# A change to a kernel

A Trainium2 kernel in Tile for eight cores. Each change is traced through the code before it is run; then its result is given, and at the end why.

## The inputs

From the reference program:

~~~python
kernel_name = 'mk_seq_postln_d1_jaxref_r8_13f5da'
~~~

The reference program's inputs, by name, type and shape, before any split over the cores:

~~~text
L0_attn_hidden_states: bfloat16 [2, 512, 512]
L0_attn_w_in: bfloat16 [1284, 512]
L0_attn_conv_w: bfloat16 [768, 4]
L0_attn_conv_b: bfloat16 [768]
L0_attn_A_log: bfloat16 [4]
L0_attn_D: bfloat16 [4]
L0_attn_dt_bias: bfloat16 [4]
L0_attn_w_out: bfloat16 [512, 512]
L0_attn_ln1_w: bfloat16 [512]
L0_attn_ln2_w: bfloat16 [512]
L0_attn_gate_w: bfloat16 [1792, 512]
L0_attn_up_w: bfloat16 [1792, 512]
L0_attn_down_w: bfloat16 [512, 1792]
L0_ffn_w_gate: bfloat16 [8, 170, 64]
L0_ffn_w_up: bfloat16 [8, 170, 64]
L0_ffn_w_down: bfloat16 [8, 64, 170]
~~~

## The kernel

This version passes the check below.

~~~python
from contextlib import ExitStack
import numpy as np
import concourse.bass as bass
import concourse.tile as tile
from concourse import mybir
from concourse.libnrt import ArmIdentity
from concourse.replica_groups import get_dma_mask_from_physical
F32 = mybir.dt.float32
BF16 = mybir.dt.bfloat16
ALU = mybir.AluOpType
ACT = mybir.ActivationFunctionType
EPS = 1e-5
_TRIPLES = [(1, 2, 3), (1, 4, 5), (1, 7, 6), (2, 4, 6), (2, 5, 7), (3, 4, 7), (3, 6, 5)]
def _oct_signs():
    s = np.zeros((8, 8, 8))
    s[0, 0, 0] = 1.0
    for i in range(1, 8):
        s[0, i, i] = 1.0
        s[i, 0, i] = 1.0
        s[i, i, 0] = -1.0
    for a, b, c in _TRIPLES:
        for x, y, z in ((a, b, c), (b, c, a), (c, a, b)):
            s[x, y, z] = 1.0
            s[y, x, z] = -1.0
    return [[int(s[i ^ k, i, k]) for k in range(8)] for i in range(8)]
SIGN = _oct_signs()
ARRIVALS = (1, 2, 4, 3, 5, 6, 7)
SG = ((1, 1), (1, -1), (-1, 1), (-1, -1))
def input_shard_spec():
    return {}
def kernel(tc, ins, outs):
    nc = tc.nc
    P = "L0_attn_"
    ins = {k: v[tuple(slice(None) for _ in v.shape)] for k, v in ins.items()}
    out_d = outs[0][:, :, :].flatten_outer_dims()
    x_d = ins[P + "hidden_states"].flatten_outer_dims()
    w_in = ins[P + "w_in"]
    HV = (slice(0, 256), slice(256, 512))
    with (
        nc.allow_low_precision(reason="bf16 operands, f32 accumulation"),
        nc.allow_non_contiguous_dma(reason="small parameter vectors"),
        tc.sbuf_pool(name="w", bufs=1) as wp,
        tc.sbuf_pool(name="act", bufs=1) as ap,
        tc.psum_pool(name="ps", bufs=8) as pp,
        ExitStack() as ctx,
    ):
        def ps(name, dt=F32):
            return pp.tile([128, 512 if dt == F32 else 1024], dt, name=name, tag="b")
        def mm(out, lhsT, rhs, start, stop, **kw):
            nc.tensor.matmul(out, lhsT=lhsT, rhs=rhs, start=start, stop=stop, **kw)
        def ts(out, in0, s1, op0=ALU.mult, s2=None, op1=None, eng=None):
            kw = {} if op1 is None else {"op1": op1}
            (eng or nc.vector).tensor_scalar(out=out, in0=in0, scalar1=s1, scalar2=s2, op0=op0, **kw)
        def tt(out, in0, in1, op, eng=None):
            (eng or nc.vector).tensor_tensor(out=out, in0=in0, in1=in1, op=op)
        def rsqrt(out, a, b):
            tt(out, a, b, ALU.add, eng=nc.gpsimd)
            tt(out, out, nhalf[:], ALU.pow, eng=nc.gpsimd)
        def stt(out, in0, scalar, in1, op0, op1, **kw):
            nc.vector.scalar_tensor_tensor(out=out, in0=in0, scalar=scalar, in1=in1, op0=op0, op1=op1, **kw)
        def act(out, in_, func, **kw):
            nc.scalar.activation(out=out, in_=in_, func=func, **kw)
        ctx.enter_context(tc.manual_schedule(engines={
            mybir.EngineType.PE, mybir.EngineType.Activation, mybir.EngineType.DVE, mybir.EngineType.Pool,
            mybir.EngineType.SP}))
        LNEXP = "natural_log_exp_and_others"
        nc.scalar.preload_act_table_set(LNEXP)
        wbx = wp.tile([128, 4, 256], BF16, name="wbx")
        xs = [ap.tile([128, 512], BF16, name=f"x{s}") for s in range(4)]
        for arm in tc.SwitchCoreId([mybir.EngineType.Activation, mybir.EngineType.Pool], n=128):
            for s, eng in ((3, nc.scalar), (1, nc.gpsimd), (2, nc.scalar), (0, nc.gpsimd)):
                chunk = (arm.logical + s + 5) % 8
                eng.dma_start(out=xs[s][:], in_=x_d[chunk * 128:chunk * 128 + 128, :])
        ones = wp.tile([128, 128], BF16, name="ones")
        nc.vector.memset(ones[:], 1.0)
        par = {n: wp.tile([128, w], BF16, name="par" + n) for n, w in (("c", 512), ("1", 128), ("d", 512), ("2", 128), ("h", 12))}
        for n in ("1", "d", "c", "2", "h"):
            nc.vector.memset(par[n][:], 0.0)
        heat = wp.tile([128, 512], BF16, name="heat")
        nc.vector.memset(heat[:], 0.0)
        def warm(n, cols=512):
            heatp = ps("heatp")
            for _ in range(n):
                mm(heatp[:, 0:cols], ones[:], heat[:, 0:cols], True, True)
        ident = wp.tile([128, 128], BF16, name="ident")
        nc.gpsimd.affine_select(out=ident[:], in_=ones[:], pattern=[[-1, 128]], compare_op=ALU.is_equal,
                                fill=0.0, base=0, channel_multiplier=1)
        cw = wp.tile([128, 6, 4], BF16, name="cw")
        cb = wp.tile([128, 768], BF16, name="cb")
        half1 = wp.tile([128, 128], BF16, name="half1")
        hp = wp.tile([128, 3, 4], F32, name="hp")
        nc.vector.memset(half1[:], 0.5)
        nc.vector.memset(cb[:], 0.0)
        later = wp.tile([128, 128], BF16, name="later")
        tri = wp.tile([128, 128], BF16, name="tri")
        nc.gpsimd.dma_start(out=par["d"][0:4, :], in_=w_in[1280:1284, :])
        nc.gpsimd.dma_start(out=par["h"][0:1, 0:4], in_=ins[P + "dt_bias"].unsqueeze(0))
        og = wp.tile([80, 17, 64], BF16, name="og")
        ou = wp.tile([80, 17, 64], BF16, name="ou")
        od = wp.tile([128, 4, 170], BF16, name="od")
        def load_up(t, n, part, eng):
            rr = (slice(0, 9), slice(9, 17))[part]
            eng.dma_start(out=t[:, rr, :], in_=ins[n].rearrange("j (g r) d -> (j g) r d", r=17)[:, rr, :])
        def load_down(lo, eng):
            eng.dma_start(out=od[:, lo:lo + 2, :],
                                in_=ins["L0_ffn_w_down"].rearrange("k (q r) d -> (k q) r d", r=4)[:, lo:lo + 2, :])
        load_up(og, "L0_ffn_w_gate", 0, nc.scalar)
        nc.gpsimd.dma_start(out=par["h"][0:1, 4:8], in_=ins[P + "A_log"].unsqueeze(0))
        nc.gpsimd.dma_start(out=par["h"][0:1, 8:12], in_=ins[P + "D"].unsqueeze(0))
        load_up(og, "L0_ffn_w_gate", 1, nc.gpsimd)
        nc.gpsimd.dma_start(out=cb[0:1, :], in_=ins[P + "conv_b"].unsqueeze(0))
        nc.gpsimd.dma_start(out=par["2"][0:4, :], in_=ins[P + "ln2_w"].rearrange("(k p) -> k p", p=128))
        nc.gpsimd.affine_select(out=later[:], in_=ones[:], pattern=[[-1, 128]], compare_op=ALU.is_gt,
                                fill=0.0, base=0, channel_multiplier=1)
        nc.gpsimd.affine_select(out=tri[:], in_=ones[:], pattern=[[1, 128]], compare_op=ALU.is_ge,
                                fill=0.0, base=0, channel_multiplier=-1)
        diag = wp.tile([128, 24, 128], BF16, name="diag")
        cwf = cw[:].rearrange("p g j -> p (g j)")
        def diags(lo, hi):
            nc.gpsimd.affine_select(
                out=diag[:, lo:hi, :], in_=cwf[:, lo:hi].unsqueeze(2).to_broadcast([128, hi - lo, 128]),
                pattern=[[0, hi - lo], [-1, 128]], compare_op=ALU.is_equal, fill=0.0, base=0, channel_multiplier=1)
        wdt = wp.tile([128, 4, 4], BF16, name="wdt")
        wc = wp.tile([128, 4, 512], BF16, name="wc")
        wz = wp.tile([128, 4, 512], BF16, name="wz")
        wo = wp.tile([128, 4, 512], BF16, name="wo")
        nc.sync.dma_start(out=par["1"][0:4, :], in_=ins[P + "ln1_w"].rearrange("(k p) -> k p", p=128))
        nc.sync.dma_start_transpose(out=wbx[:], in_=w_in[512:768, :])
        nc.sync.dma_start(out=par["c"][0:6, :], in_=ins[P + "conv_w"].rearrange("(g p) j -> g (p j)", p=128))
        nc.sync.dma_start_transpose(out=wc[:], in_=w_in[768:1280, :])
        nc.sync.dma_start_transpose(out=wz[:], in_=w_in[0:512, :])
        nc.sync.dma_start_transpose(out=wo[:], in_=ins[P + "w_out"][:, :])
        GR = [(0, 4), (4, 3), (7, 4), (11, 3)]
        wg = [wp.tile([128, 4, 896], BF16, name=f"wg{i}") for i in range(2)]
        wu = wp.tile([128, 4, 1792], BF16, name="wu")
        wdq = []
        WD = (7, 5, 2)
        wd = [wp.tile([128, n, 512], BF16, name=f"wd{i}") for i, n in enumerate(WD)]
        for i in range(2):
            nc.sync.dma_start_transpose(out=wg[i][:], in_=ins[P + "gate_w"][i * 896:(i + 1) * 896, :])
        nc.sync.dma_start_transpose(out=wu[:], in_=ins[P + "up_w"][:, :])
        for i, c0 in enumerate((0, 7 * 128, 12 * 128)):
            nc.sync.dma_start_transpose(out=wd[i][:], in_=ins[P + "down_w"][:, c0:c0 + WD[i] * 128])
        for t, n in zip(wd, WD):
            wdq += [t[:, m, :] for m in range(n)]
        pv = nc.vector.partition_id()
        steps = wp.tile([128, 7], F32, name="steps")
        nc.vector.memset(steps[:, 0:3], 0.0)
        nc.vector.memset(steps[:, 3:7], 1.0)
        mask = wp.tile([128, 4], F32, name="mask")
        nc.vector.tensor_copy(out=mask[:], in_=steps[:, bass.ds(pv % 4, 4)])
        eps1 = wp.tile([128, 1], F32, name="eps1")
        nc.vector.memset(eps1[:], EPS)
        every = ap.tile([128, 8, 512], BF16, name="every")
        sums = ap.tile([128, 5], F32, name="sums")
        nc.vector.memset(sums[:], 0.0)
        negm = wp.tile([128, 128], BF16, name="negm")
        nc.vector.memset(negm[:], -1.0 / 512)
        onesf = wp.tile([128, 128], F32, name="onesf")
        nc.vector.memset(onesf[:], 1.0)
        sgn = wp.tile([128, 2], F32, name="sgn")
        nc.vector.memset(sgn[0:64, 0:1], 1.0)
        nc.vector.memset(sgn[64:128, 0:1], -1.0)
        nc.vector.memset(sgn[0:64, 1:2], -1.0)
        nc.vector.memset(sgn[64:128, 1:2], 1.0)
        xpre = ap.tile([128, 515], BF16, name="xpre")
        bpre = ap.tile([128, 515], BF16, name="bpre")
        cpre = ap.tile([128, 4, 131], BF16, name="cpre")
        nc.vector.memset(xpre[:, 0:3], 0.0)
        nc.vector.memset(bpre[:, 0:3], 0.0)
        Am = ap.tile([128, 8, 128], BF16, name="Am")
        Ar = ap.tile([128, 4, 128], BF16, name="Ar")
        odp = wp.tile([128, 4, 256], BF16, name="odp")
        ss = ap.tile([128, 4], F32, name="ss")
        r1 = ap.tile([128, 4], F32, name="r1")
        junk = ap.tile([128, 512], F32, name="junk")
        junkv = ap.tile([128, 512], BF16, name="junkv")
        dg = wp.tile([128, 4, 128], BF16, name="dg")
        xtp = {s: ps("xt_ps", BF16) for s in (1, 2)}
        own = ps("own_ps")
        xtp[0] = ps("xt_ps", BF16)
        warm(3)
        mones = wp.tile([128, 3, 128], BF16, name="mones")
        for s in range(3):
            ts(mones[:, s, :], ones[:], mask[:, s:s + 1])
        ln1f = wp.tile([128, 4], F32, name="ln1f")
        xT = ap.tile([128, 4, 515], BF16, name="xT")
        OWN = slice(387, 515)
        r3 = ap.tile([128, 1], F32, name="r3")
        nc.vector.memset(r1[:, 3:4], 1.0)
        def square(s):
            act(junk[:], xs[s][:], ACT.Square, accum_out=ss[:, s:s + 1])
        def rscale(out, lo, hi):
            act(out, ss[:, lo:hi], ACT.Ln, scale=1.0 / 512, bias=eps1[:])
            act(out, out, ACT.Exp, scale=-0.5)
        def plain_t(s):
            for k in range(4):
                nc.tensor.transpose(xtp[s][:, k * 128:(k + 1) * 128], xs[s][:, k * 128:(k + 1) * 128], ident[:])
        def by_ln1(out, in_):
            tt(out, in_, ln1f[:].unsqueeze(2).to_broadcast([128, 4, out.shape[2]]), ALU.mult)
        def evac(s):
            by_ln1(xT[:, :, s * 128:s * 128 + 128], xtp[s][:, 0:512].rearrange("p (k t) -> p k t", t=128))
        def project(s):
            rows = slice(s * 128, (s + 1) * 128)
            for g, t in ((0, xp), (1, bp)):
                for k in range(4):
                    mm(t[:, rows], wbx[:, k, g * 128:(g + 1) * 128],
                       xT[:, k, OWN if s == 3 else rows], k == 0, k == 3)
        square(3)
        rscale(r3[:], 3, 4)
        square(2)
        wdp = ps("wdp")
        mm(wdp[:, 16:20], par["1"][:], ident[:, 0:4], True, True)
        nc.vector.tensor_copy(out=ln1f[:], in_=wdp[:, 16:20])
        plain_t(1)
        evac(1)
        ts(dg[:, 3, :], ident[:], r3[:])
        warm(1, 256)
        plain_t(2)
        evac(2)
        nc.vector.tensor_copy(out=xT[:, :, 384:387], in_=xT[:, :, 381:384])
        plain_t(0)
        evac(0)
        for k in range(4):
            mm(own[:, k * 128:(k + 1) * 128], xs[3][:, k * 128:(k + 1) * 128], dg[:, 3, :], True, True)
        dtp = ps("dtp")
        xp, bp = ps("xp"), ps("bp")
        project(1)
        by_ln1(xT[:, :, OWN], own[:].rearrange("p (k t) -> p k t", t=128))
        cr = par["c"][:].rearrange("g (p j) -> g j p", j=4)
        for j in range(4):
            mm(wdp[:, 24 + j * 6:30 + j * 6], cr[:, j, :], ident[:, 0:6], True, True)
        for k in range(4):
            mm(wdp[:, k * 4:k * 4 + 4], par["d"][:, k * 128:(k + 1) * 128], ident[:, 0:4], True, True)
        square(1)
        square(0)
        nc.scalar.copy(out=wdt[:].rearrange("p k h -> p (k h)"), in_=wdp[:, 0:16])
        act(cw[:].rearrange("p g j -> p j g"), wdp[:, 24:48].rearrange("p (j g) -> p j g", j=4), ACT.Copy, scale=0.5)
        project(2)
        rscale(r1[:, 0:3], 0, 3)
        def dt_proj(s):
            for k in range(4):
                mm(dtp[:, s * 4:s * 4 + 4], xT[:, k, OWN if s == 3 else slice(s * 128, s * 128 + 128)], wdt[:, k, :], k == 0, k == 3)
        project(0)
        for s in range(3):
            dt_proj(s)
        project(3)
        dt_proj(3)
        act(dg[:, 0, :], ident[:], ACT.Copy, scale=r1[:, 0:1])
        for s in (1, 2):
            ts(dg[:, s, :], ident[:], r1[:, s:s + 1])
        nc.vector.memset(odp[:], 0.0)
        mm(wdp[:, 48:60], ones[:], par["h"][:], True, True)
        nc.scalar.copy(out=hp[:].rearrange("p n h -> p (n h)"), in_=wdp[:, 48:60])
        negA = wp.tile([128, 4], F32, name="negA")
        act(negA[:], hp[:, 1, :], ACT.Exp)
        load_up(ou, "L0_ffn_w_up", 0, nc.gpsimd)
        diags(0, 8)
        load_up(ou, "L0_ffn_w_up", 1, nc.gpsimd)
        diags(8, 16)
        nc.scalar.copy(out=xpre[:, 387:515], in_=xp[:, 384:512])
        nc.scalar.copy(out=bpre[:, 387:515], in_=bp[:, 384:512])
        rbp = ps("rbp")
        rb = ap.tile([128, 384], BF16, name="rb")
        v = ap.tile([128, 4, 4], F32, name="v")
        nv = ap.tile([128, 4, 4], F32, name="nv")
        dt = ap.tile([128, 4, 4], F32, name="dt")
        dtm = ap.tile([128, 4, 4], F32, name="dtm")
        a = ap.tile([128, 4, 4], F32, name="a")
        nA = wp.tile([128, 4, 4], F32, name="nA")
        ab = ap.tile([128, 16], BF16, name="ab")
        alo = ap.tile([128, 16], BF16, name="alo")
        af = a[:].rearrange("p s h -> p (s h)")
        tt(v[:], dtp[:, 0:16].rearrange("p (s h) -> p s h", s=4), r1[:].unsqueeze(2).to_broadcast([128, 4, 4]), ALU.mult)
        tt(v[:], v[:], hp[:, 0, :].unsqueeze(1).to_broadcast([128, 4, 4]), ALU.add)
        stt(nv[:], v[:], -1.0, v[:], ALU.mult, ALU.min)
        stt(nA[:], mask[:].unsqueeze(2).to_broadcast([128, 4, 4]), -1.0, negA[:].unsqueeze(1).to_broadcast([128, 4, 4]),
            ALU.mult, ALU.mult)
        for s in range(3):
            mm(rbp[:, s * 128:(s + 1) * 128], mones[:, s, :], dg[:, s, :], True, True)
        nc.scalar.copy(out=rb[:], in_=rbp[:, 0:384])
        cps = [ps("c_ps") for hh in range(2)]
        for hh in range(2):
            for h in range(2):
                for k in range(4):
                    hd_ = hh * 2 + h
                    mm(cps[hh][:, h * 131:(h + 1) * 131], wc[:, k, hd_ * 128:(hd_ + 1) * 128], xT[:, k, 384:515], k == 0, k == 3)
        tt(xpre[:, 3:387], xp[:, 0:384], rb[:], ALU.mult)
        act(nv[:], nv[:], ACT.Exp)
        act(nv[:], nv[:], ACT.Ln, bias=1.0)
        nc.scalar.preload_act_table_set("exp_and_others")
        stt(dt[:], v[:], 0.0, nv[:], ALU.max, ALU.add)
        tt(a[:], dt[:], nA[:], ALU.mult)
        aU = [ap.tile([128, 4, 128], BF16, name=f"aU{i}") for i in range(2)]
        nc.vector.tensor_copy(out=ab[:], in_=af)
        tt(alo[:], af, ab[:], ALU.subtract)
        for i, t in enumerate((ab, alo)):
            nc.gpsimd.affine_select(
                out=aU[i][:], in_=t[:, 12:16].unsqueeze(2).to_broadcast([128, 4, 128]),
                pattern=[[0, 4], [1, 128]], compare_op=ALU.is_ge, fill=0.0, base=0, channel_multiplier=-1)
        diags(16, 24)
        load_down(0, nc.gpsimd)
        dI = wp.tile([128, 4, 128], BF16, name="dI")
        nc.gpsimd.affine_select(
            out=dI[:], in_=hp[:, 2, :].unsqueeze(2).to_broadcast([128, 4, 128]),
            pattern=[[0, 4], [-1, 128]], compare_op=ALU.is_equal, fill=0.0, base=0, channel_multiplier=1)
        tt(bpre[:, 3:387], bp[:, 0:384], rb[:], ALU.mult)
        tt(dtm[:], dt[:], mask[:].unsqueeze(2).to_broadcast([128, 4, 4]), ALU.mult)
        for hh, cp in ((0, nc.vector.tensor_copy), (1, nc.scalar.copy)):
            c3 = cps[hh][:, 0:262].rearrange("p (h q) -> p h q", h=2)
            cp(out=cpre[:, 2 * hh:2 * hh + 2, 3:131], in_=c3[:, :, 3:131])
            tt(cpre[:, 2 * hh:2 * hh + 2, 0:3], c3[:, :, 0:3], rb[:, 381:384].unsqueeze(1).to_broadcast([128, 2, 3]), ALU.mult)
        sc = ap.tile([128, 3], F32, name="sc")
        tht = ap.tile([128, 6], F32, name="tht")
        sud = ap.tile([128, 1], F32, name="sud")
        isud = ap.tile([128, 1], F32, name="isud")
        raw = {n: wp.tile([128, w], BF16, name="raw" + n) for n, w in (("1", 1360), ("m", 512), ("r", 512))}
        low = {n: wp.tile([128, w], BF16, name="low" + n) for n, w in (("1", 1360), ("m", 512), ("r", 512))}
        nhalf = wp.tile([128, 1], F32, name="nhalf")
        nc.vector.memset(nhalf[:], -0.5)
        W1 = {sg: wp.tile([128, 4, 340], BF16, name=f"W1{n}") for n, sg in enumerate(SG)}
        Wm = {sg: wp.tile([128, 8, 64], BF16, name=f"Wm{n}") for n, sg in enumerate((1, -1))}
        Wr = {sg: wp.tile([128, 8, 64], BF16, name=f"Wr{n}") for n, sg in enumerate(SG)}
        def sum_parts():
            part = ap.tile([128, 3, 3], BF16, name="part")
            rest = ap.tile([128, 3], F32, name="rest")
            tt(sums[:, 0:1], sums[:, 0:1], sums[:, 3:4], ALU.add)
            nc.vector.tensor_copy(out=part[:, 0, :], in_=sums[:, 0:3])
            tt(rest[:], sums[:, 0:3], part[:, 0, :], ALU.subtract)
            nc.vector.tensor_copy(out=part[:, 1, :], in_=rest[:])
            tt(part[:, 2, :], rest[:], part[:, 1, :], ALU.subtract)
            return part
        def scales(part):
            tot = ps("tot")
            for i in range(3):
                mm(tot[:, 0:3], ones[:], part[:, i, :], i == 0, i == 2)
            ts(sc[:], tot[:, 0:3], 1.0 / 87040)
            ts(tht[:, 0:3], sc[:], 0.5)
            ts(tht[:, 3:6], sc[:], -0.5)
            tt(sud[:], sc[:, 1:2], sc[:, 2:3], ALU.mult)
            nc.vector.reciprocal(out=isud[:], in_=sud[:])
        def rows_down(lo, part):
            aa = slice(lo, lo + 2)
            wf = od[:, aa, :].rearrange("p a (g r) -> p a r g", r=17)
            cp = nc.gpsimd.tensor_copy
            if part == 0:
                cp(out=odp[:, aa, 0:120].rearrange("p a (r g) -> p a r g", g=10), in_=wf[:, :, 0:12, :])
                cp(out=odp[:, aa, 120:128], in_=wf[:, :, 12, 0:8])
            else:
                for o in (128, 192):
                    cp(out=odp[:, aa, o:o + 2], in_=wf[:, :, 12, 8:10])
                    cp(out=odp[:, aa, o + 2:o + 42].rearrange("p a (r g) -> p a r g", g=10), in_=wf[:, :, 13:17, :])
        def oct_up(c, o):
            w = (og, ou)[c][:].rearrange("p r d -> p (r d)")
            for t in range(9):
                n = 128 if t < 8 else 64
                nc.tensor.transpose(o[0:n, t * 80:t * 80 + 80], w[:, t * 128:t * 128 + n], ident[0:80, 0:80])
        def ev_up(c, o, j2, rp, ev):
            src = o[rp * 64:rp * 64 + 64, 0:720].rearrange("p (t a j g) -> p a t j g", t=9, a=4, j=2)[:, :, 0:9 - rp, j2, :]
            dst = raw["1"][j2 * 64:j2 * 64 + 64, :].rearrange("p (a c r g) -> p a c r g", a=4, c=2, g=10)[:, :, c, rp::2, :]
            ev(dst, src)
        def oct_down(dmr, blk):
            for a_ in range(4):
                o = blk * 512 + a_ * 128
                nc.tensor.transpose(dmr[:, o:o + 128], odp[:, a_, blk * 128:(blk + 1) * 128], ident[:])
        def ternary(out, n, c, view=None, eng=None):
            v = view or (lambda t: t)
            ts(v(low[n][:]), v(raw[n][:]), tht[:, 3 + c:4 + c], ALU.is_lt, eng=eng)
            ts(v(out), v(raw[n][:]), tht[:, c:c + 1], ALU.is_gt, eng=eng)
        def ev_act(o, i):
            nc.scalar.copy(out=o, in_=i)
        def ev_dve(o, i):
            nc.vector.tensor_copy(out=o, in_=i)
        def flat(t):
            return t[:].rearrange("p j d -> p (j d)")
        xt = ap.tile([128, 4, 128], BF16, name="xt")
        bt = ap.tile([128, 3, 128], BF16, name="bt")
        bT = ap.tile([128, 128], BF16, name="bT")
        cT = ap.tile([128, 512], BF16, name="cT")
        ln2row = wp.tile([128, 512], BF16, name="ln2row")
        for k in range(4):
            mm(rbp[:, k * 128:(k + 1) * 128], ident[:, k:k + 1].to_broadcast([128, 128]), par["2"][:], True, True)
        xcp = ps("xc_ps")
        for s in range(4):
            o = xcp[:, s * 128:(s + 1) * 128]
            for j in range(4):
                mm(o, xpre[:, s * 128 + j:s * 128 + j + 128], diag[:, j, :], j == 0, False)
            mm(o, half1[:], cb[:, 0:128], False, True)
        wsp = ps("wsp")
        for i, t in enumerate((ab, alo)):
            mm(wsp[:, 0:12], later[:], t[:, 0:12], i == 0, False)
            mm(wsp[:, 0:8], ones[:], t[:, 4:12], False, False)
            mm(wsp[:, 0:4], ones[:], t[:, 8:12], False, i == 1)
        segp = ps("segp")
        csp = ps("csp")
        aUf = [t[:].rearrange("p h q -> p (h q)") for t in aU]
        mm(segp[:], later[:], aUf[0], True, False)
        mm(segp[:], later[:], aUf[1], False, True)
        mm(csp[:], ones[:], aUf[0], True, False)
        mm(csp[:], ones[:], aUf[1], False, True)
        bcp = ps("bc_ps")
        o = bcp[:, 384:512]
        for j in range(4):
            mm(o, diag[:, 4 + j, :], bpre[:, 384 + j:512 + j], j == 0, False)
        mm(o, cb[:, 128:256], half1[:], False, True)
        for s in range(3):
            o = bcp[:, s * 128:(s + 1) * 128]
            for j in range(4):
                mm(o, bpre[:, s * 128 + j:s * 128 + j + 128], diag[:, 4 + j, :], j == 0, False)
            mm(o, half1[:], cb[:, 128:256], False, True)
        ccp = [ps("cc_ps") for _ in range(2)]
        for h in range(4):
            o = ccp[h // 2][:, (h % 2) * 128:(h % 2) * 128 + 128]
            for j in range(4):
                mm(o, diag[:, 8 + h * 4 + j, :], cpre[:, h, j:j + 128], j == 0, False)
            mm(o, cb[:, 256 + h * 128:384 + h * 128], half1[:], False, True)
        zt = [ps("z_ps") for _ in range(2)]
        def zproj(hs):
            for h in hs:
                for k in range(4):
                    mm(zt[h // 2][:, (h % 2) * 128:(h % 2) * 128 + 128], wz[:, k, h * 128:(h + 1) * 128], xT[:, k, OWN], k == 0, k == 3)
        wt = ap.tile([128, 12], F32, name="wt")
        L = ap.tile([128, 4, 128], BF16, name="L")
        Lf = L[:].rearrange("p h q -> p (h q)")
        E = ap.tile([128, 512], BF16, name="E")
        th = ap.tile([128, 512], F32, name="th")
        junkb = ap.tile([128, 1088], BF16, name="junkb")
        nc.vector.tensor_copy(out=ln2row[:], in_=rbp[:])
        act(th[:], xcp[:], ACT.Tanh)
        stt(xt[:].rearrange("p s c -> p (s c)"), th[:], 1.0, xcp[:], ALU.add, ALU.mult)
        act(wt[:], wsp[:, 0:12], ACT.Exp)
        tt(wt[:], wt[:], dtm[:].rearrange("p s h -> p (s h)")[:, 0:12], ALU.mult)
        xw = ap.tile([128, 3, 4, 128], BF16, name="xw")
        tt(xw[:, 0], xt[:, 0, :].unsqueeze(1).to_broadcast([128, 4, 128]),
           wt[:, 0:4].unsqueeze(2).to_broadcast([128, 4, 128]), ALU.mult, eng=nc.gpsimd)
        load_down(2, nc.gpsimd)
        act(Lf, segp[:], ACT.Exp)
        act(E[:], csp[:], ACT.Exp)
        nc.scalar.preload_act_table_set("silu_and_others")
        for s in (2, 1):
            for h in range(4):
                ts(xw[:, s, h, :], xt[:, s, :], wt[:, s * 4 + h:s * 4 + h + 1])
        act(bt[:].rearrange("p s c -> p (s c)"), bcp[:, 0:384], ACT.Silu, scale=2.0)
        act(bT[:], bcp[:, 384:512], ACT.Silu, scale=2.0)
        for h in range(4):
            stt(L[:, h, :], L[:, h, :], dt[:, 3, h:h + 1], tri[:], ALU.mult, ALU.mult)
        stp = ps("stp")
        cE = ap.tile([128, 512], BF16, name="cE")
        att = ap.tile([128, 512], BF16, name="att")
        prev = ap.tile([128, 512], BF16, name="prev")
        zs = ap.tile([128, 512], F32, name="zs")
        yz = ap.tile([128, 512], BF16, name="yz")
        gp = [ps("gp") for _ in range(2)]
        dIf = dI[:].rearrange("p h q -> p (h q)")
        def state(n, s):
            mm(stp[:], bt[:, s, :], xw[:, s, :, :].rearrange("p h c -> p (h c)"), n == 0, n == 2)
        state(0, 2)
        for i in range(2):
            act(cT[:, HV[i]], ccp[i][:, 0:256], ACT.Silu, scale=2.0)
            mm(gp[i][:, 0:256], bT[:], cT[:, HV[i]], True, True)
            state(i + 1, i)
        tt(cE[:, HV[0]], cT[:, HV[0]], E[:, HV[0]], ALU.mult)
        tt(att[:, HV[0]], gp[0][:, 0:256], Lf[:, HV[0]], ALU.mult)
        tt(cE[:, HV[1]], cT[:, HV[1]], E[:, HV[1]], ALU.mult)
        tt(att[:, HV[0]], att[:, HV[0]], dIf[:, HV[0]], ALU.add)
        tt(att[:, HV[1]], gp[1][:, 0:256], Lf[:, HV[1]], ALU.mult)
        tt(att[:, HV[1]], att[:, HV[1]], dIf[:, HV[1]], ALU.add)
        def og_sum(lo, hi, col):
            act(junkb[0:80, lo:hi], og[:].rearrange("p r d -> p (r d)")[:, lo:hi], ACT.Abs, accum_out=sums[0:80, col:col + 1])
        og_sum(0, 576, 0)
        nc.scalar.copy(out=prev[:], in_=stp[:])
        rows_down(0, 0)
        rows_down(0, 1)
        rows_down(2, 0)
        yp = gp
        hps = [ps("hps") for _ in range(2)]
        def gated(i):
            for h in (2 * i, 2 * i + 1):
                mm(yp[i][:, (h % 2) * 128:(h % 2) * 128 + 128], prev[:, h * 128:(h + 1) * 128], cE[:, h * 128:(h + 1) * 128],
                   h % 2 == 0, False)
            mm(yp[i][:, 0:256], xt[:, 3, :], att[:, HV[i]], False, True)
            for h in (2 * i, 2 * i + 1):
                c = slice(h * 128, h * 128 + 128)
                tt(yz[:, c], yp[i][:, (h % 2) * 128:(h % 2) * 128 + 128], zs[:, c], ALU.mult)
        zproj((0, 1))
        act(zs[:, HV[0]], zt[0][:, 0:256], ACT.Silu)
        og_sum(576, 1088, 3)
        zproj((2,))
        gated(0)
        zproj((3,))
        act(zs[:, HV[1]], zt[1][:, 0:256], ACT.Silu)
        gated(1)
        for i in range(2):
            mm(hps[i][:, 0:256], ident[:], xs[3][:, HV[i]], True, False)
        for i, h in ((0, 0), (1, 0), (0, 1), (1, 1), (0, 2), (0, 3), (1, 2), (1, 3)):
            mm(hps[i][:, 0:256], yz[:, h * 128:(h + 1) * 128], wo[:, h, HV[i]], False, h == 3)
        ssa = ap.tile([128, 2], F32, name="ssa")
        r2 = ap.tile([128, 1], F32, name="r2")
        h2 = ap.tile([128, 512], BF16, name="h2")
        root = float(512 ** -0.5)
        act(junk[:, HV[0]], hps[0][:, 0:256], ACT.Square, scale=root, accum_out=ssa[:, 0:1])
        act(junk[:, HV[1]], hps[1][:, 0:256], ACT.Square, scale=root, accum_out=ssa[:, 1:2])
        ts(ssa[:, 0:1], ssa[:, 0:1], EPS, ALU.add)
        for i in range(2):
            tt(h2[:, HV[i]], hps[i][:, 0:256], ln2row[:, HV[i]], ALU.mult)
        rsqrt(r2[:], ssa[:, 1:2], ssa[:, 0:1])
        rows_down(2, 1)
        dg2 = ap.tile([128, 128], BF16, name="dg2")
        h2T = ap.tile([128, 4, 128], BF16, name="h2T")
        h2p = [ps("h2_ps") for _ in range(2)]
        ots = [ps("ot_ps", BF16) for _ in range(2)]
        for c in range(2):
            oct_up(c, ots[c])
        for j2 in range(2):
            for rp in range(2):
                ev_up(0, ots[0], j2, rp, ev_act)
        ev_up(1, ots[1], 0, 0, ev_dve)
        ts(dg2[:], ident[:], r2[:])
        dmr = ps("dmr", BF16)
        oct_down(dmr, 0)
        dm, dr = dmr[:, 0:512], dmr[:, 512:1024]
        for i in range(2):
            mm(hps[i][:, 0:256], ident[:], xs[3][:, HV[i]], False, False, skip_group_check=True)
        for k in range(4):
            mm(h2p[k // 2][:, (k % 2) * 128:(k % 2) * 128 + 128], h2[:, k * 128:(k + 1) * 128], dg2[:], True, True)
        oct_down(dmr, 1)
        for k in range(4):
            (ev_dve, ev_act)[k // 2](h2T[:, k, :], h2p[k // 2][:, (k % 2) * 128:(k % 2) * 128 + 128])
        act(junkb[0:80, :], ou[:].rearrange("p r d -> p (r d)"), ACT.Abs, accum_out=sums[0:80, 1:2])
        ev_up(1, ots[1], 0, 1, ev_dve)
        ev_up(1, ots[1], 1, 0, ev_dve)
        ev_up(1, ots[1], 1, 1, ev_dve)
        mp = hps
        gts, uts, sgs, ams = [], [], [], []
        def mlp_half(i, gate):
            m0, n = GR[i]
            t = ps("g_ps" if gate else "u_ps")
            late = gate and i == 0
            order = [(m, k) for k in range(4) for m in range(m0, m0 + n)] if late else [(m, k) for m in range(m0, m0 + n) for k in range(4)]
            for m, k in order:
                w = wg[m // 7][:, k, (m % 7) * 128:(m % 7) * 128 + 128] if gate else wu[:, k, m * 128:(m + 1) * 128]
                mm(t[:, (m - m0) * 128:(m - m0 + 1) * 128], w, h2T[:, k, :], (m, k) == (m0, 0) if late else k == 0, k == 3,
                   skip_group_check=True)
            (gts if gate else uts).append(t)
        def mlp_down(blocks, hf):
            for q in blocks:
                i = max(g for g in range(4) if GR[g][0] <= q)
                m = q - GR[i][0]
                mm(mp[hf][:, 0:256], ams[i][:, m * 128:(m + 1) * 128], wdq[q][:, HV[hf]], False, q == 13,
                   skip_group_check=True)
        def mlp_act(i):
            n = GR[i][1] * 128
            sg = ap.tile([128, 512], F32, name="sg", bufs=4)
            act(sg[:, 0:n], gts[i][:, 0:n], ACT.Silu)
            sgs.append(sg)
        def mlp_mul(i):
            n = GR[i][1] * 128
            am = ap.tile([128, 512], BF16, name="am", bufs=4)
            tt(am[:, 0:n], uts[i][:, 0:n], sgs[i][:, 0:n], ALU.mult)
            ams.append(am)
        w1 = {sg: t[:].rearrange("p a c -> p (a c)") for sg, t in W1.items()}
        def ternary_up(c):
            ternary(w1[1, 1], "1", c, lambda t: t.rearrange("p (a c) -> p a c", a=4)[:, :, c * 170:(c + 1) * 170])
        mlp_half(0, True)
        mlp_act(0)
        act(junkb[:, 0:680], od[:].rearrange("p a d -> p (a d)"), ACT.Abs, accum_out=sums[:, 2:3])
        part = sum_parts()
        mlp_half(1, True)
        mlp_act(1)
        ev_act(raw["r"][0:64, :].rearrange("p (x r) -> p r x", r=4), dr[0:64, :].rearrange("p (r x) -> p r x", r=4))
        tv = dr[64:128, :].rearrange("p (r a b q) -> p r a b q", r=4, a=4, b=2)
        rv = raw["r"][64:128, :].rearrange("p (a b q r) -> p r a b q", r=4, a=4, b=2)
        for b in range(2):
            ev_act(rv[:, :, :, b, :], tv[:, :, :, 1 - b, :])
        nc.vector.memset(Ar[:], 0.0)
        mlp_half(2, True)
        mlp_act(2)
        ev_act(raw["m"][:].rearrange("p (x r) -> p r x", r=4), dm.rearrange("p (r x) -> p r x", r=4))
        mlp_half(3, True)
        mlp_act(3)
        scales(part)
        ternary(flat(Wr[1, 1]), "r", 2, eng=nc.gpsimd)
        tt(flat(Wr[1, 1]), flat(Wr[1, 1]), low["r"][:], ALU.subtract, eng=nc.gpsimd)
        ternary_up(0)
        mlp_half(0, False)
        mlp_mul(0)
        ternary_up(1)
        tt(w1[1, 1], w1[1, 1], low["1"][:], ALU.subtract)
        mlp_half(1, False)
        mlp_mul(1)
        act(w1[-1, 1], w1[1, 1], ACT.Copy, scale=sgn[:, 1:2])
        ts(w1[1, -1], w1[1, 1], sgn[:, 0:1])
        mlp_half(2, False)
        mlp_mul(2)
        act(w1[-1, -1], w1[1, 1], ACT.Copy, scale=-1.0)
        ternary(flat(Wm[1]), "m", 2)
        mlp_half(3, False)
        mlp_mul(3)
        tt(flat(Wm[1]), flat(Wm[1]), low["m"][:], ALU.subtract)
        ts(flat(Wm[-1]), flat(Wm[1]), -1.0)
        for lo, hi, hf in ((0, 7, 0), (0, 7, 1), (7, 12, 0), (7, 11, 1), (12, 14, 0), (11, 14, 1)):
            mlp_down(range(lo, hi), hf)
        def moments(name, halves):
            st = ap.tile([128, len(halves), 6], F32, name=name + "st")
            for i, part in enumerate(halves):
                nc.vector.bn_stats(out=st[:, i, :], in_=part)
            mv = ap.tile([128, 2], F32, name=name + "mv")
            nc.vector.bn_aggr(out=mv[:], in_=st[:].rearrange("p i s -> p (i s)"))
            return mv
        rs1 = ap.tile([128, 1], F32, name="rs1")
        scg = ap.tile([128, 1], F32, name="scg")
        unit = ap.tile([128, 1], F32, name="unit")
        unit2 = ap.tile([128, 1], F32, name="unit2")
        lnu = ap.tile([128, 1], F32, name="lnu")
        y = ap.tile([128, 512], BF16, name="y")
        xq = ap.tile([128, 512], BF16, name="xq")
        x2T = [ap.tile([128, 512], BF16, name=f"x2T{i}") for i in range(2)]
        x2p = [ps("x2_ps") for _ in range(2)]
        ysum = ap.tile([128, 2], F32, name="ysum")
        nd = ap.tile([128, 2, 128], BF16, name="nd")
        for i in range(2):
            act(y[:, HV[i]], mp[i][:, 0:256], ACT.Copy, accum_out=ysum[:, i:i + 1])
        l1st = ap.tile([128, 3, 6], F32, name="l1st")
        mv1 = ap.tile([128, 2], F32, name="mv1")
        def raw_half(i):
            for m in (2 * i, 2 * i + 1):
                mm(x2p[i][:, (m % 2) * 128:(m % 2) * 128 + 128], y[:, m * 128:(m + 1) * 128], ident[:], m == 0, False,
                   skip_group_check=True)
        def off_mean(n, i):
            mm(x2p[i][:, 0:256].rearrange("p (m t) -> p m t", m=2), negm[:], nd[:, n, :].unsqueeze(1).to_broadcast([128, 2, 128]),
               (n, i) == (0, 1), n == 1, skip_group_check=True)
        ts(nd[:, 0, :], ident[:], ysum[:, 0:1])
        nc.vector.bn_stats(out=l1st[:, 0, :], in_=mp[0][:, 0:128])
        ts(nd[:, 1, :], ident[:], ysum[:, 1:2])
        nc.vector.bn_stats(out=l1st[:, 1, :], in_=mp[0][:, 128:256])
        nc.vector.bn_stats(out=l1st[:, 2, :], in_=mp[1][:, 0:256])
        raw_half(0)
        off_mean(0, 0)
        off_mean(0, 1)
        raw_half(1)
        off_mean(1, 0)
        off_mean(1, 1)
        for m, ev in ((0, ev_dve), (2, ev_act), (3, ev_act)):
            ev(x2T[0][:, m * 128:m * 128 + 128], x2p[m // 2][:, (m % 2) * 128:(m % 2) * 128 + 128])
        nc.vector.bn_aggr(out=mv1[:], in_=l1st[:].rearrange("p i s -> p (i s)"))
        ev_dve(x2T[0][:, 128:256], x2p[0][:, 128:256])
        rsqrt(rs1[:], mv1[:, 1:2], eps1[:])
        tt(scg[:], rs1[:], sc[:, 0:1], ALU.mult, eng=nc.gpsimd)
        nc.gpsimd.tensor_copy(out=x2T[1][64:128, :], in_=x2T[0][0:64, :])
        nc.gpsimd.tensor_copy(out=x2T[1][0:64, :], in_=x2T[0][64:128, :])
        for i in range(2):
            ts(xq[:, HV[i]], mp[i][:, 0:256], mv1[:, 0:1], ALU.subtract, isud[:], ALU.mult)
        tt(unit[:], rs1[:], sud[:], ALU.mult, eng=nc.gpsimd)
        tt(unit2[:], unit[:], unit[:], ALU.mult, eng=nc.gpsimd)
        gu = {}
        amT = ap.tile([128, 8, 128], BF16, name="amT")
        arT = ap.tile([128, 4, 128], BF16, name="arT")
        fp = [ps("fp") for _ in range(3)]
        KS = ((0, 4), (4, 6), (6, 8))
        FC = [slice(64 * lo, 64 * hi) for lo, hi in KS]
        started = [False] * 3
        def gate_up(k, between=None):
            parts = ((0, 170), (170, 340)) if between else ((0, 340),)
            ts_ = [ps("gu_ps") for _ in parts]
            for t, (lo, hi) in zip(ts_, parts):
                for m in (0, 2, 1, 3):
                    i0, i1 = (2 * m, 2 * m + 1) if k % 2 == 0 else (2 * m + 1, 2 * m)
                    mm(t[:, lo:hi], x2T[k % 2][:, m * 128:(m + 1) * 128],
                       W1[SIGN[i0][k], SIGN[i1][k]][:, (i0 ^ k) // 2, lo:hi], m == 0, m == 3)
            t, t0 = ts_[-1], ts_[0]
            sg = ap.tile([128, 170], F32, name="osg", bufs=2)
            act(sg[:], t0[:, 0:170], ACT.Silu, scale=scg[:])
            if between:
                between()
            tt(Am[:, k, :], t[:, 170:298], sg[:, 0:128], ALU.mult)
            tt(Ar[:, k // 2, (k % 2) * 64:(k % 2) * 64 + 42], t[:, 298:340], sg[:, 128:170], ALU.mult)
        def trans(src, dst, evac):
            t = ps("at_ps", BF16)
            nc.tensor.transpose(t[:, 0:128], src, ident[:])
            evac(dst, t[:, 0:128])
        def down(lhs, w, last=False, hfs=(0, 1, 2)):
            for hf in hfs:
                lo, hi = KS[hf]
                for k in range(lo, hi):
                    mm(fp[hf][:, (k - lo) * 64:(k - lo) * 64 + 64], lhs, w(k), not started[hf], last and k == hi - 1,
                       skip_group_check=True)
                    started[hf] = True
        def residual():
            for t, c in zip(fp, FC):
                mm(t[:, 0:c.stop - c.start], ident[:], xq[:, c], False, False, skip_group_check=True)
        def down_main(i, hfs=(0, 1, 2)):
            down(amT[:, i, :], lambda k: Wm[SIGN[i][k]][:, i ^ k, :], hfs=hfs)
        def down_rem(m, last=False, hfs=(0, 1, 2)):
            down(arT[:, m, :], lambda k: Wr[SIGN[2 * m][k], SIGN[2 * m + 1][k]][:, (2 * m) ^ k, :], last, hfs)
        def tmain(k, evac=None):
            trans(Am[:, k, :], amT[:, k, :], evac or (ev_dve if k % 2 else ev_act))
        def trem(m, evac=ev_dve):
            trans(Ar[:, m, :], arT[:, m, :], evac)
        gate_up(0)
        gate_up(2)
        gate_up(4)
        tmain(0)
        gate_up(6)
        ts(flat(Wr[1, -1]), flat(Wr[1, 1]), sgn[:, 0:1])
        down_main(0)
        tmain(2)
        gate_up(1)
        ts(flat(Wr[-1, 1]), flat(Wr[1, 1]), sgn[:, 1:2])
        ts(flat(Wr[-1, -1]), flat(Wr[1, 1]), -1.0)
        down_main(2)
        tmain(4)
        gate_up(3)
        down_main(4)
        residual()
        tmain(6)
        gate_up(5)
        down_main(6)
        tmain(1)
        trem(0)
        gate_up(7, lambda: (tmain(3, ev_dve), trem(1, ev_dve)))
        down_main(1)
        down_rem(0)
        tmain(5, ev_dve)
        trem(2)
        nc.scalar.preload_act_table_set(LNEXP)
        act(lnu[:], unit[:], ACT.Ln)
        down_main(3)
        down_rem(1, hfs=(0,))
        tmain(7)
        trem(3)
        down_rem(1, hfs=(1, 2))
        for hf in range(3):
            down_main(5, hfs=(hf,))
            down_rem(2, hfs=(hf,))
            down_main(7, hfs=(hf,))
            down_rem(3, last=True, hfs=(hf,))
        mine = ap.tile([128, 512], BF16, name="mine")
        mv2 = moments("l2", [t[:, 0:c.stop - c.start] for t, c in zip(fp, FC)])
        rs2 = ap.tile([128, 1], F32, name="rs2")
        cen = ap.tile([128, 512], BF16, name="cen")
        late = ap.tile([128, 256], F32, name="late")
        for t, c in zip(fp[1:], FC[1:]):
            nc.scalar.copy(out=late[:, c.start - 256:c.stop - 256], in_=t[:, 0:128])
        act(rs2[:], mv2[:, 1:2], ACT.Ln, scale=unit2[:], bias=eps1[:])
        act(rs2[:], rs2[:], ACT.Exp, scale=-0.5, bias=lnu[:])
        ts(cen[:, 0:256], fp[0][:, 0:256], mv2[:, 0:1], ALU.subtract)
        ts(cen[:, 256:512], late[:], mv2[:, 0:1], ALU.subtract)
        ts(mine[:], cen[:], rs2[:])
        cores = {c.logical: c for c in (ArmIdentity(k, n=128) for k in range(128))}
        od_ = out_d.rearrange("(r p) f -> p r f", r=8)
        with tc.collective(replica_groups=[list(range(8))], shared_outs=[every[:]], sems=len(ARRIVALS)) as cc:
            for arm in tc.SwitchCoreId([mybir.EngineType.Pool, mybir.EngineType.SP, mybir.EngineType.Activation], n=128):
                rank = arm.logical % 8
                base = arm.logical - rank
                root = cores[base].pa
                masks = [get_dma_mask_from_physical(cores[base + q].pa.phys, root.phys) for q in range(8)]
                if rank:
                    cc.remote_dma(every[:, rank, :], mine[:], remote_sem=cc.sems[ARRIVALS.index(rank)], pid=root.pnc, routing_id=root.rid,
                                  dma_engine_mask=masks[rank])
                    continue
                cc.wait_entry_barrier(synchronizes=[])
                nc.sync.dma_start(out=od_[:, 0, :], in_=mine[:])
                for sem, q in zip(cc.sems, ARRIVALS):
                    cc.wait_inc(sem, masks[q].bit_count(), acquire=[every[:, q, :]])
                    (nc.scalar if q in (1, 4, 5, 7) else nc.sync).dma_start(out=od_[:, q, :], in_=every[:, q, :])
~~~

## The check

Each version is built for the chip and then run in the instruction-level simulator with its race detector on. The run must end, and the outputs must be finite and agree with the reference within bounds. A version can fail by a data race, a semaphore race, a deadlock, NaN or inf, wrong values, a read of memory that it has not written, or a refusal by the build. The simulator fills memory that was never written with NaN and refuses most reads of bytes that still belong to an earlier tile. Tile gives a tile its slot at its first write; tiles of one tag take their slots in the order in which the code first writes them, while other ready work may be reordered; a deadlock over slots is found when the kernel is built. The race detector takes semaphore waits and drains, with what follows from them, as order. Queue order serves between TensorE's matmuls and transposes, except in the row-tile case below; on another engine it does not order a compute instruction's write after an earlier compute instruction's read, whatever the distance. It also counts as data races, when nothing orders them, two engines on one PSUM bank and 32-partition quadrant, reads included; two matmuls from different row tiles of one tiling mode into one bank and quadrant; and two Pool instructions in which different Q7 cores both read or both write the same 16 partitions, the cores being counted from each operand's start partition. A wait on an engine's compute instruction covers its earlier compute instructions. Most reads of SBUF or PSUM bytes last written under another tensor's name are refused, padding included.

## Change 1, to the kernel above

~~~diff
--- before.py
+++ after.py
@@ -73,8 +73,8 @@
                 eng.dma_start(out=xs[s][:], in_=x_d[chunk * 128:chunk * 128 + 128, :])
         ones = wp.tile([128, 128], BF16, name="ones")
         nc.vector.memset(ones[:], 1.0)
-        par = {n: wp.tile([128, w], BF16, name="par" + n) for n, w in (("c", 512), ("1", 128), ("d", 512), ("2", 128), ("h", 12))}
-        for n in ("1", "d", "c", "2", "h"):
+        par = {n: wp.tile([128, w], BF16, name="par" + n) for n, w in (("c", 512), ("1", 128), ("d", 512), ("2", 128), ("b", 4), ("h", 8))}
+        for n in ("1", "d", "c", "b", "2", "h"):
             nc.vector.memset(par[n][:], 0.0)
         heat = wp.tile([128, 512], BF16, name="heat")
         nc.vector.memset(heat[:], 0.0)
@@ -94,7 +94,7 @@
         later = wp.tile([128, 128], BF16, name="later")
         tri = wp.tile([128, 128], BF16, name="tri")
         nc.gpsimd.dma_start(out=par["d"][0:4, :], in_=w_in[1280:1284, :])
-        nc.gpsimd.dma_start(out=par["h"][0:1, 0:4], in_=ins[P + "dt_bias"].unsqueeze(0))
+        nc.gpsimd.dma_start(out=par["b"][0:1, :], in_=ins[P + "dt_bias"].unsqueeze(0))
         og = wp.tile([80, 17, 64], BF16, name="og")
         ou = wp.tile([80, 17, 64], BF16, name="ou")
         od = wp.tile([128, 4, 170], BF16, name="od")
@@ -105,8 +105,8 @@
             eng.dma_start(out=od[:, lo:lo + 2, :],
                                 in_=ins["L0_ffn_w_down"].rearrange("k (q r) d -> (k q) r d", r=4)[:, lo:lo + 2, :])
         load_up(og, "L0_ffn_w_gate", 0, nc.scalar)
-        nc.gpsimd.dma_start(out=par["h"][0:1, 4:8], in_=ins[P + "A_log"].unsqueeze(0))
-        nc.gpsimd.dma_start(out=par["h"][0:1, 8:12], in_=ins[P + "D"].unsqueeze(0))
+        nc.gpsimd.dma_start(out=par["h"][0:1, 0:4], in_=ins[P + "A_log"].unsqueeze(0))
+        nc.gpsimd.dma_start(out=par["h"][0:1, 4:8], in_=ins[P + "D"].unsqueeze(0))
         load_up(og, "L0_ffn_w_gate", 1, nc.gpsimd)
         nc.gpsimd.dma_start(out=cb[0:1, :], in_=ins[P + "conv_b"].unsqueeze(0))
         nc.gpsimd.dma_start(out=par["2"][0:4, :], in_=ins[P + "ln2_w"].rearrange("(k p) -> k p", p=128))
@@ -232,9 +232,11 @@
             mm(wdp[:, 24 + j * 6:30 + j * 6], cr[:, j, :], ident[:, 0:6], True, True)
         for k in range(4):
             mm(wdp[:, k * 4:k * 4 + 4], par["d"][:, k * 128:(k + 1) * 128], ident[:, 0:4], True, True)
+        mm(wdp[:, 48:52], ones[:], par["b"][:], True, True)
         square(1)
         square(0)
         nc.scalar.copy(out=wdt[:].rearrange("p k h -> p (k h)"), in_=wdp[:, 0:16])
+        nc.scalar.copy(out=hp[:, 0, :], in_=wdp[:, 48:52])
         act(cw[:].rearrange("p g j -> p j g"), wdp[:, 24:48].rearrange("p (j g) -> p j g", j=4), ACT.Copy, scale=0.5)
         project(2)
         rscale(r1[:, 0:3], 0, 3)
@@ -250,10 +252,7 @@
         for s in (1, 2):
             ts(dg[:, s, :], ident[:], r1[:, s:s + 1])
         nc.vector.memset(odp[:], 0.0)
-        mm(wdp[:, 48:60], ones[:], par["h"][:], True, True)
-        nc.scalar.copy(out=hp[:].rearrange("p n h -> p (n h)"), in_=wdp[:, 48:60])
         negA = wp.tile([128, 4], F32, name="negA")
-        act(negA[:], hp[:, 1, :], ACT.Exp)
         load_up(ou, "L0_ffn_w_up", 0, nc.gpsimd)
         diags(0, 8)
         load_up(ou, "L0_ffn_w_up", 1, nc.gpsimd)
@@ -274,10 +273,9 @@
         tt(v[:], dtp[:, 0:16].rearrange("p (s h) -> p s h", s=4), r1[:].unsqueeze(2).to_broadcast([128, 4, 4]), ALU.mult)
         tt(v[:], v[:], hp[:, 0, :].unsqueeze(1).to_broadcast([128, 4, 4]), ALU.add)
         stt(nv[:], v[:], -1.0, v[:], ALU.mult, ALU.min)
-        stt(nA[:], mask[:].unsqueeze(2).to_broadcast([128, 4, 4]), -1.0, negA[:].unsqueeze(1).to_broadcast([128, 4, 4]),
-            ALU.mult, ALU.mult)
         for s in range(3):
             mm(rbp[:, s * 128:(s + 1) * 128], mones[:, s, :], dg[:, s, :], True, True)
+        mm(wdp[:, 52:60], ones[:], par["h"][:], True, True)
         nc.scalar.copy(out=rb[:], in_=rbp[:, 0:384])
         cps = [ps("c_ps") for hh in range(2)]
         for hh in range(2):
@@ -287,6 +285,9 @@
                     mm(cps[hh][:, h * 131:(h + 1) * 131], wc[:, k, hd_ * 128:(hd_ + 1) * 128], xT[:, k, 384:515], k == 0, k == 3)
         tt(xpre[:, 3:387], xp[:, 0:384], rb[:], ALU.mult)
         act(nv[:], nv[:], ACT.Exp)
+        act(negA[:], wdp[:, 52:56], ACT.Exp)
+        stt(nA[:], mask[:].unsqueeze(2).to_broadcast([128, 4, 4]), -1.0, negA[:].unsqueeze(1).to_broadcast([128, 4, 4]),
+            ALU.mult, ALU.mult)
         act(nv[:], nv[:], ACT.Ln, bias=1.0)
         nc.scalar.preload_act_table_set("exp_and_others")
         stt(dt[:], v[:], 0.0, nv[:], ALU.max, ALU.add)
@@ -298,6 +299,7 @@
             nc.gpsimd.affine_select(
                 out=aU[i][:], in_=t[:, 12:16].unsqueeze(2).to_broadcast([128, 4, 128]),
                 pattern=[[0, 4], [1, 128]], compare_op=ALU.is_ge, fill=0.0, base=0, channel_multiplier=-1)
+        nc.vector.tensor_copy(out=hp[:, 2, :], in_=wdp[:, 56:60])
         diags(16, 24)
         load_down(0, nc.gpsimd)
         dI = wp.tile([128, 4, 128], BF16, name="dI")
~~~

### Trace

1. Hunks in diff order.
 - `par` gains "b" [128,4] BF16; "h" shrinks from 12 to 8 columns; the memset loop covers "b".
 - The `dt_bias` DMA now goes to `par["b"][0:1, :]`; `A_log` goes to `par["h"][0:1, 0:4]` and `D` to `par["h"][0:1, 4:8]`.
 - A new matmul writes `wdp[:, 48:52]` from `par["b"]`, and ACT copies it to `hp[:, 0, :]`.
 - The old 12-column matmul, its copy into all of `hp`, and the early `negA` Exp go.
 - The `nA` stt moves down, and `wdp[:, 52:60]` is written after the three `rbp` matmuls.
 - `negA` is now Exp of `wdp[:, 52:56]`, between the Exp and Ln of `nv`; `nA` follows.
 - DVE copies `wdp[:, 56:60]` to `hp[:, 2, :]` after the `aU` selects. The life of `wdp`, pool tag "b" (8 banks), grows.

2. Parameter tiles. `par["b"]` is zeroed over 128 x 4, then row 0 is loaded with four values. `par["h"]` is zeroed over 128 x 8, then row 0 gets columns 0:4 and 4:8, which is all eight. Each DMA overlaps its memset in bytes, and both come from tracked tile accesses, so Tile places a wait on the DVE memset. The SBUF change is a few bytes, one small tile, so no sum is needed. The three sources keep the shape (1,4) that they had, and the queue is still Pool, so any cast stays legal.

3. Values of the broadcasts. A matmul gives `ones.T @ par`: each output row m is the sum over 128 partitions, and only partition 0 is nonzero. `wdp[:, 48:52]` is therefore dt_bias on every partition. `wdp[:, 52:60]` holds A_log in 52:56 and D in 56:60. The readers take 48:52 for `hp[:, 0, :]`, 52:56 for `negA`, 56:60 for `hp[:, 2, :]`. The indices match the roles in the old layout (0 bias, 1 A_log, 2 D).

4. Is a part of `hp` now read unwritten? `hp[:, 1, :]` is no longer written. The printed readers are `hp[:, 0, :].unsqueeze(1)` in the `v` addition and `hp[:, 2, :].unsqueeze(2)` in the `dI` select. The one reader of index 1, `act(negA[:], hp[:, 1, :], ACT.Exp)`, is removed. The `hp[:, 0, :]` copy stands before `v`, and the `hp[:, 2, :]` copy stands before `dI` in the code. Both are cross-engine read-after-write pairs on one tile (ACT to DVE, DVE to Pool), for which Tile emits semaphores.

5. Is `negA` or `nA` read too early? `negA` is written in ACT after `act(nv[:], nv[:], ACT.Exp)`, and its stt is the next line on DVE. `nA` is written there, and its only reader `tt(a[:], dt[:], nA[:], ALU.mult)` comes later, after `dt`. The formula `mask * -1 * exp(A_log)` is unchanged. The tile `negA` is still created before its use.

6. Activation tables. `LNEXP` is loaded, and `preload_act_table_set("exp_and_others")` comes only after the Ln of `nv`. The new Exp falls between Exp and Ln. The Trainium skill, in "ScalarE: Activation LUTs", states that `natural_log_exp_and_others` holds both functions, so the Exp evaluates on a loaded entry. The plain copies are in every set.

7. PSUM accumulate bits. Both new matmuls use start and stop True. By "PSUM — Partial Sum Buffer" in the Trainium skill, such a first matmul clears the bits of the whole bank but not the data. Other groups in `wdp` (16:20, 24:48, 0:16, 48:52) are each single matmuls with start and stop True, so none is open when 48:52 or 52:60 is written. The values in 0:16 and 24:48 stay readable. No later matmul adds to `wdp`.

8. Bank sharing by engines. The accesses to `wdp` after the wide set of matmuls are: ACT copy 0:16, ACT copy 48:52, ACT cw 24:48, PE write 52:60, ACT Exp 52:56, DVE copy 56:60. The PE write must follow the ACT reads of the same bank, although their columns differ. Tile serializes every same-bank pair of two engines within a tensor, which covers this. For ACT Exp against DVE copy there is a data chain too: `nA` on DVE reads `negA`, so DVE waits for the Exp, and the copy of 56:60 is later in DVE's order. Could the `rbp` matmuls next to the new one collide? They are another bank and the same engine. That pair closes.

9. Slots of tag "b". Is there a cycle now that `wdp` lives longer? First writes run: heatp, `wdp`, xtp1, second heatp, xtp2, xtp0, own, xp, bp, dtp, rbp, c_ps, c_ps, xc_ps, wsp, segp, csp. Heat, xtp and own tiles have had their last access before `rbp`: own is last read by `by_ln1(xT[:, :, OWN], ...)`. At the second c_ps the live tiles are at most wdp, xp, bp, dtp, rbp, c0, c1, which is 7 of 8. Then xc_ps takes the eighth. wsp needs one freed, and `dtp` is last read in the `v` product, whose inputs need only work already issued.

10. Does any release before wsp wait on a tile behind it? `wdp` is last read by the DVE copy. Ahead of it on DVE are xpre (needs rb, from the rbp matmuls), nA, dt, a, ab and alo. ACT ahead has rb, Exp of `nv`, `negA` and Ln. All depend on PE instructions up to `wdp[:, 52:60]`, before the c_ps matmuls. Nothing there waits for xc_ps or later. `bp` and the c_ps tiles are released by later DVE and ACT work that needs no PE work behind the c_ps matmuls. No cycle forms.

11. Queue waits across engines. PE at 52:60 waits for the `A_log` and `D` DMAs, issued early on Pool before the `diags`. Pool's selects in front of those DMAs need only `ones`. PE at 48:52 waits for the `dt_bias` DMA, issued earlier still. ACT's new copy waits on that PE matmul, whose own waits are that DMA and earlier reads of `wdp`. Pool's `dI` waits for the DVE copy; `diags(16, 24)` and `load_down(0, ...)` stand in front and do not feed DVE before it. No loop closes.

12. Operand legality. The DVE copy has one PSUM input and an fp32 SBUF output. `act` reads fp32 PSUM into fp32 SBUF. Matmul operands are BF16 with 4 and 8 moving columns, inside one bank. No Pool instruction touches PSUM: `dI` still reads `hp`, in SBUF. The stt for `nA` has both inputs starting at partition 0, so the quadrant hazard does not arise.

13. Weighing. Nothing found breaks a value, a wait or a slot. The riskiest new access is the PE write of `wdp[:, 52:60]` among ACT and DVE uses of the same bank, with `wdp` held past both c_ps tiles. The same-bank serialization and the count of 7 live slots at `cps = [ps("c_ps") for hh in range(2)]` close it. The forecast is that this version passes.

Verdict before the run: it passes the check (chance of passing: 92 in 100).

### Result

The version passed the check.

## Why change 1 passed

A near version read memory that it had not written, or went out of bounds:

~~~text
concourse.bass_interp.WorkerFailure: Worker process crashed during simulation: 1 (exit code 1), 2 (exit code 1), 3 (exit code 1), 4 (exit code 1), 5 (exit code 1), 6 (exit code 1), 7 (exit code 1), 8 (exit code 1)
Worker 1 raised RuntimeError: Attempt to read data for sbuf tensor negA_838 (id: 62) accessed memory that's uninitialized
(The other workers' errors are in this exception's `raised`, and on stderr.)
~~~

From that version to this one:

~~~diff
--- before.py
+++ after.py
@@ -285,8 +285,8 @@
                     mm(cps[hh][:, h * 131:(h + 1) * 131], wc[:, k, hd_ * 128:(hd_ + 1) * 128], xT[:, k, 384:515], k == 0, k == 3)
         tt(xpre[:, 3:387], xp[:, 0:384], rb[:], ALU.mult)
+        act(nv[:], nv[:], ACT.Exp)
+        act(negA[:], wdp[:, 52:56], ACT.Exp)
         stt(nA[:], mask[:].unsqueeze(2).to_broadcast([128, 4, 4]), -1.0, negA[:].unsqueeze(1).to_broadcast([128, 4, 4]),
             ALU.mult, ALU.mult)
-        act(nv[:], nv[:], ACT.Exp)
-        act(negA[:], wdp[:, 52:56], ACT.Exp)
         act(nv[:], nv[:], ACT.Ln, bias=1.0)
         nc.scalar.preload_act_table_set("exp_and_others")
~~~

The easiest place to break was the first use of `negA`. The change deletes `act(negA[:], hp[:, 1, :], ACT.Exp)` and makes `act(negA[:], wdp[:, 52:56], ACT.Exp)` its only writer. The code holds the reader, the `stt` that fills `nA`, below that line, so Tile's tracking sees a write followed by a read and makes DVE wait for ACT. `nA` in turn stands above its only reader, `tt(a[:], dt[:], nA[:], ALU.mult)`.

The near version had the same lines with the `stt` above both Exp lines. Dependencies follow the order in which the code writes the accesses, so a write that comes later gives the reader nothing to wait for. It can only be ordered after the read. The simulator stopped there: "Attempt to read data for sbuf tensor negA_838 (id: 62) accessed memory that's uninitialized". The lines that differ between the two versions are exactly this order.

The rule comes from the code's order, Tile's dependency tracking and the message. The Trainium skill adds that `natural_log_exp_and_others` holds exp and ln, so the Exp of `negA` between the Exp and the Ln of `nv` needs no other table set. Reads of `hp` are covered too: index 1 has no reader left, and indices 0 and 2 are written above theirs. A chip was not run.

The trace in hindsight. The forecast was right. Step 5 decided it: it asked whether `negA` or `nA` is read too early and closed it with the place of the `stt` below the Exp, which is the very order that the near version lacked. Step 4 did the same for `hp`. Step 13 ranked the write of `wdp[:, 52:60]` as the riskiest access, while the near version's run broke on `negA`. The count in step 9 holds: wdp, xp, bp, dtp, rbp and two c_ps tiles are 7 of 8. The pass settles the doubts about slots, queue cycles and the shared bank for the simulator.

To carry over. When a change removes a tile's early writer and gives it a later one, check that every reader of the part of that tile that the new writer fills, and of what is computed from that part, stands below the new writer in the code.
